# A change to a kernel

A Trainium2 kernel in raw Bass. Each change is traced through the code before it is run; then its result is given, and at the end why.

## The inputs

The reference program's inputs, by name, type and shape:

~~~text
x: float32 [4, 512, 512]
ctx_2048: float32 [4, 64, 512]
mask_BxS2_ik0: int32 [4, 64]
g_xattn: float32 [1]
g_ffn: float32 [1]
L0_xattn_Wq: float32 [512, 512]
L0_xattn_bq: float32 [512]
L0_xattn_Wk: float32 [512, 512]
L0_xattn_bk: float32 [512]
L0_xattn_Wv: float32 [512, 512]
L0_xattn_bv: float32 [512]
L0_xattn_Wo: float32 [512, 512]
L0_xattn_bo: float32 [512]
L0_xattn_ln_gamma: float32 [512]
L0_xattn_ln_beta: float32 [512]
L0_xattn_residual_scale: float32 []
L0_ffn_gate_weight: float32 [8, 512]
L0_ffn_gate_up_proj: float32 [8, 2048, 512]
L0_ffn_down_proj: float32 [8, 512, 1024]
~~~

## The kernel

This version passes the check below. Parts that the changes do not touch are left out, as marked.

~~~python
import concourse.bass as bass
from concourse import mybir
from contextlib import ExitStack
ALU = mybir.AluOpType
ACT = mybir.ActivationFunctionType
AX = mybir.AxisListType
F32 = mybir.dt.float32
F32R = mybir.dt.float32r
I32 = mybir.dt.int32
F16 = mybir.dt.float16
P = 128
H = 512
KC = H // P
NB = 4
S = 512
TT = S // P
NT = NB * TT
TOK = NB * S
T = 64
CT = (NB + 1) * T
NH, HD = 16, 32
PAIRS = NH // 2
E = 8
# ... lines 24 to 29 left out
MAXT = TOK * TOPK // P + E - 1
V_ORDER = (3, 0, 1, 2)
SLOTT = MAXT + 3
EPS = 1e-5
INV_SCALE = float(HD) ** -0.5
CLIP = 50.0 / INV_SCALE
NEG_BIG = -3.0e38
# ... lines 37 to 43 stand in the diff
            return scope.enter_context(nc.sbuf_tensor(name, shape, dt))
        def sem(name):
            return st.enter_context(nc.semaphore(name))
        bank = [st.enter_context(nc.psum_tensor(f"bank{i}", [P, 512], F32)) for i in range(8)]
        h_dram = nc.dram_tensor("h_rows", [TOK + P, HW], F32).ap()
        h_rows = h_dram.rearrange("(n p) d -> n p d", p=P)[:, :, 0:H]
        h_cw = h_dram.rearrange("(n p) d -> p n d", p=P)[:, 0:NT, H:HW]
        pad_cw = h_dram.rearrange("(n p) d -> n p d", p=P)[NT][:, H:HW]
        out_rows = out.rearrange("(n p) d -> n p d", p=P)
# ... lines 53 to 60 stand in the diff
        w_nxt = sb("w_nxt", [P, 1])
        tile_tab = sb("tile_tab", [P, SLOTT, 4], I32)
        n_tiles = sb("n_tiles", [P, 4], I32)
# ... lines 64 to 73 left out
        pa = ExitStack()
        o_un = sb("o_un", [P, KC, S], F32, pa)
        sc = sb("sc", [P, 2, S], F32, pa)
        ex = sb("ex", [P, 2, S], F32, pa)
        o_hi = sb("o_hi", [P, KC, S], F32R, pa)
        o_lo = sb("o_lo", [P, KC, S], F32R, pa)
        dh = sb("dh", [P, TT, H], F32, pa)
        xr = sb("xr", [P, TT, H], F32, pa)
        w_hi = sb("w_hi", [P, 2, KC, H], F32R, pa)
        w_lo = sb("w_lo", [P, 2, KC, H], F32R, pa)
        kvw = ExitStack()
        wk_hi, wk_lo, wv_hi, wv_lo = (sb(n, [P, KC, H], F32R, kvw) for n in ("wk_hi", "wk_lo", "wv_hi", "wv_lo"))
        kvw.close()
        xt_hi = sb("xt_hi", [P, KC, S], F32R, pa)
        xt_lo = sb("xt_lo", [P, KC, S], F32R, pa)
        q_hi = sb("q_hi", [P, KC, S], F32R, pa)
        q_lo = sb("q_lo", [P, KC, S], F32R, pa)
        cts = ExitStack()
        c_hi = sb("c_hi", [P, KC, CT], F32R, cts)
        c_lo = sb("c_lo", [P, KC, CT], F32R, cts)
        cts.close()
        ex_hi = sb("ex_hi", [P, RING, S], F32R, pa)
        ex_lo = sb("ex_lo", [P, RING, S], F32R, pa)
        ht = sb("ht", [P, 2, KC, P], F32, pa)
        k_all = sb("k_all", [P, KC, NB * T], F32, pa)
        crs = ExitStack()
        c_raw = sb("c_raw", [P, KC, CT], F32, crs)
        crs.close()
        v_all = sb("v_all", [P, NB + 1, H], F32, pa)
        kbd_hi = sb("kbd_hi", [P, KC, P], F32R, pa)
# ... lines 104 to 108 left out
        bo_two = sb("bo_two", [P, H], F32R, pa)
        bsel = sb("bsel", [P, 2, KC, 4, HD], F32R, pa)
        ones_s = sb("ones_s", [LO_ROW + NH, KC, 4, HD], F32, pa)
        den = sb("den", [LO_ROW + NH, S // 2], F32, pa)
        rden = sb("rden", [LO_ROW + NH, S // 2], F32, pa)
        r_two = sb("r_two", [P, S // 2], F32R, pa)
# ... lines 115 to 123 stand in the diff
        rs_a = sb("rs_a", [P, TT], F32, pa)
        mn_a = sb("mn_a", [P, TT], F32, pa)
        nm_a = sb("nm_a", [P, TT], F32, pa)
# ... lines 127 to 187 left out
        def f32(ap):
            return ap.bitcast(F32)
        wload = [sem(f"attn_weights{w}_loaded") for w in range(4)]
        cload, xload, rload, crload, setup = (sem(n) for n in
            ("constants_loaded", "x_loaded", "residual_loaded", "context_loaded", "pool_setup"))
        gates_ready, w_hi_done, w_lo_done = sem("gates_ready"), sem("attn_w_hi"), sem("attn_w_lo")
        dset, row_load = sem("vector_setup"), sem("bias_rows_loaded")
# ... lines 195 to 199 left out
        c_h, c_l, kv_mm, kv_sb, k_h, k_l, v_h, v_l = (sem(n) for n in
            ("context_hi", "context_lo", "kv_product", "kv_biased", "k_hi_placed", "k_lo_placed",
             "v_hi_placed", "v_lo_placed"))
        q_mm, q_h, q_l = sem("q_product"), sem("q_hi_done"), sem("q_lo_done")
# ... lines 204 to 214 left out
        bo_done = sem("delta_bias_split")
        h_tr, h_ev, lg_mm, lg_done = (sem(n) for n in ("h_transposed", "h_evacuated", "logits_product", "logits_done"))
        x1_store = [sem(f"x1_tile{t}_stored") for t in range(TT)]
        h_store = [sem(f"h_tile{t}_stored") for t in range(TT)]
        pad_store = sem("pad_rows_stored")
# ... lines 220 to 232 left out
        def product3(eng, psum, a_hi, a_lo, b_hi, b_lo, n=KC, first=True, last=True):
            for k in range(n):
                for j, (a, b) in enumerate(((a_hi, b_hi), (a_hi, b_lo), (a_lo, b_hi))):
                    mm = eng.matmul(psum, a(k), b(k), start=(first and k == 0 and j == 0),
                                    stop=(last and k == n - 1 and j == 2))
            return mm
        k_bank = (bank[0], bank[1], bank[6], bank[7])
        LAST = NB - 1
        tail_bank = (bank[4], bank[5], bank[6], bank[7])
        weight_halves = ((wk_hi[:, :, :], wk_lo[:, :, :]), (wv_hi[:, :, :], wv_lo[:, :, :]),
                         (w_hi[:, 0, :, :], w_lo[:, 0, :, :]), (w_hi[:, 1, :, :], w_lo[:, 1, :, :]))
        def h_bank(t, tail):
            return bank[t if tail else t % 2]
        def v_heads(n, q, g):
            v = v_all[g * T:g * T + T, bass.ds(n + 1 - g, 1), :].rearrange("p o (m a d) -> p (o m) a d", m=KC, a=4)
            return v[:, :, 2 * q + g, :]
        def plain(eng):
# ... lines 250 to 258 stand in the diff
                    wk_load[k - 1] if k else wload[0], 16)
            sp.dma_start(raw[:, 1, :], w_attn[1]).then_inc(wload[1], 16)
            sp.dma_start(xs[:, :, :], x_b[0]).then_inc(xload, 16)
# ... lines 262 to 267 stand in the diff
                    sp.dma_start(out_rows[n * TT + t], xr[:, t, :]).then_inc(x1_store[t], 16)
                    sp.wait_ge(h_done, n * TT + t + 1)
                    sp.dma_start(h_rows[n * TT + t], dh[:, t, :]).then_inc(h_store[t], 16)
            def batch(b, back):
                sp.wait_ge(hs_done, b * TT + TT)
                sp.dma_start(xs[:, :, :], x_b[b + 1]).then_inc(xload, 16)
                if back:
                    stores(b - 1)
                for t in range(TT):
                    sp.wait_ge(x1_store[t], (b + 1) * 16)
                sp.dma_start(xr[:, :, :], x_b[b]).then_inc(rload, 16)
            batch(0, False)
            with sp.Fori(1, LAST) as b:
                batch(b, True)
            stores(LAST - 1)
            sp.wait_ge(o_l, NT)
            sp.wait_ge(o_l2, KC)
            sp.wait_ge(e_l, NB * PAIRS)
            for p in range(2):
                sp.dma_start(raw[:, p, :], w_exp[0, p]).then_inc(raw_in[p], 16)
            sp.wait_ge(d_mm, NT)
            for p in range(2, GU):
                sp.dma_start(raw[:, p, :], w_exp[0, p]).then_inc(raw_in[p], 16)
            stores(LAST)
            for t in range(TT):
                sp.wait_ge(x1_store[t], 16 * (NB + 1))
                sp.wait_ge(h_store[t], 16 * (NB + 1))
            sp.wait_ge(lg_done, TT + NT)
            for p in range(GU, GU + DH):
                sp.dma_start(raw[:, p, :], w_exp[0, p]).then_inc(raw_in[p], 16)
            sp.wait_ge(cw_ready, 1)
            sp.dma_start(h_cw, cw[:, :, :]).then_inc(cw_store, 16)
            sp.wait_ge(gath, 16)
            with sp.Fori(1, E) as e:
                for p in range(GU):
                    sp.wait_ge(gu_split, (e - 1) * GU + p + 1)
                    sp.dma_start(raw[:, p, :], w_exp[e, p]).then_inc(raw_in[p], 16)
                for p in range(DH):
                    sp.wait_ge(dn_split, (e - 1) * DH + p + 1)
                    sp.dma_start(raw[:, GU + p, :], w_exp[e, GU + p]).then_inc(raw_in[GU + p], 16)
        @block.vector
        def _(dve):
            dve.sem_inc(hd_l, 2)
            dve.sem_inc(lg_done, TT)
            dve.wait_ge(crload, 16)
            dve.wait_ge(c_h, 1)
            dve.tensor_tensor(c_lo[:, :, :], c_raw[:, :, :], f32(c_hi[:, :, :]), ALU.subtract).then_inc(c_l, 1)
            def split_weight(w):
                hi, lo = (a.rearrange("p k n -> p (k n)") for a in weight_halves[w])
                dve.wait_ge(w_hi_done, w)
                if w == 3:
                    dve.scalar_tensor_tensor(out=lo, in0=raw[:, w, :], scalar=tg[:, 2:3], in1=f32(hi),
                                             op0=ALU.mult, op1=ALU.subtract).then_inc(w_lo_done, 1)
                else:
                    dve.tensor_tensor(lo, raw[:, w, :], f32(hi), ALU.subtract).then_inc(w_lo_done, 1)
            def ln_statistics(n, tiles=range(TT)):
# ... lines 324 to 337 left out
                dve.tensor_scalar(ve_a[:, :], mv_a[:, :, 1], EPS, None, ALU.add).then_inc(ln_var, 1)
            def x_low(n, k):
                dve.wait_ge(xt_h, n * KC + k + 1)
                dve.tensor_tensor(xt_lo[:, k, :], bank[k % 2][:, :], f32(xt_hi[:, k, :]),
                                  ALU.subtract).then_inc(xt_l, 1)
            def q_low(n, m):
                dve.wait_ge(q_h, n * KC + m + 1)
                dve.scalar_tensor_tensor(out=q_lo[:, m, :], in0=bank[2 + m % 2][:, :], scalar=bcol[:, 0, m:m + 1],
                                         in1=f32(q_hi[:, m, :]), op0=ALU.add, op1=ALU.subtract).then_inc(q_l, 1)
            def k_low(n):
                for g in range(4):
# ... lines 349 to 351 left out
                    dve.tensor_tensor(kbd_lo[r, :, c], k_all[r, :, bass.ds(n * T, T)], f32(kbd_hi[r, :, c]),
                                      ALU.subtract).then_inc(k_l, 1)
            def v_low(n):
                for i in range(4):
                    q, g = i // 2, i % 2
                    r = slice(g * T, g * T + T)
                    dve.wait_ge(v_h, n * 4 + i + 1)
                    dve.tensor_tensor(vbd_lo[r, :, q, 2 * q + g, :], v_heads(n, q, g),
# ... lines 360 to 365 stand in the diff
                dve.wait_ge(r_h, n + 1)
                dve.tensor_tensor(r_two[2 * LO_ROW:3 * LO_ROW + NH, :], rden[:, :], f32(r_two[0:LO_ROW + NH, :]),
                                  ALU.subtract).then_inc(r_l, 1)
            def normalise(n, m):
                dve.wait_ge(r_mm, n * KC + m + 1)
                dve.wait_ge(o_ev, n * KC + m + 1)
                dve.tensor_tensor(o_un[:, m, :], bank[m % 2][:, :], o_un[:, m, :], ALU.mult).then_inc(o_nd, 1)
            def update_and_residual(n, u, r, last=False):
                delta = None if u is None else tail_bank[u] if last else bank[2 + u % 2]
                if r is not None:
                    dve.wait_ge(dgam, n * TT + r + 1)
                    dve.wait_ge(drstd, n * TT + r + 1)
                    if last:
                        dve.wait_ge(last_xb, r + 1)
                        dve.wait_ge(x1_store[r], 16 * NB)
                    else:
                        dve.wait_ge(xb_done, n * TT + r + 1)
                    dve.scalar_tensor_tensor(out=xr[:, r, :], in0=dh[:, r, :], scalar=rs[:, r:r + 1],
                                             in1=(xs if last else xr)[:, r, :],
                                             op0=ALU.mult, op1=ALU.add).then_inc(x1_done, 1)
# ... lines 386 to 394 left out
                if r is not None:
                    dve.wait_ge(hmean, n * TT + r + 1)
                    dve.tensor_scalar(veh[:, r:r + 1], mvh[:, r, 1:2], EPS, None, ALU.add).then_inc(hvar, 1)
                if u is not None:
# ... lines 399 to 402 left out
                    dve.tensor_scalar(ve[:, u:u + 1], mv[:, u, 1:2], EPS, None, ALU.add).then_inc(dvar, 1)
                    dve.wait_ge(h_store[u], (n + 1) * 16)
                    if last:
                        dve.wait_ge(h_tr, (n - 1) * TT + u + 1)
                    dve.scalar_tensor_tensor(out=dh[:, u, :], in0=delta[:, :], scalar=mv[:, u, 0:1],
                                             in1=rows[:, 2, :], op0=ALU.subtract, op1=ALU.mult).then_inc(dgam, 1)
# ... lines 409 to 412 left out
            def clip(b, s, first=False):
                dve.wait_ge(s_mm, b * PAIRS + s + 1)
                if not first:
# ... lines 416 to 433 stand in the diff
                if front and back:
                    x_low(b + 1, 0)
# ... lines 436 to 438 left out
                if front:
# ... lines 440 to 457 left out
                if front:
                    v_low(b + 1)
                    q_low(b + 1, 2)
                    q_low(b + 1, 3)
            for k in range(KC):
                dve.wait_ge(wk_h, k + 1)
                dve.tensor_tensor(wk_lo[:, k, :], raw[:, 0, k * H:(k + 1) * H], f32(wk_hi[:, k, :]),
# ... lines 465 to 471 stand in the diff
            for m in range(KC):
                kb = dve.tensor_scalar(k_all[:, m, :], k_bank[m][:, 0:NB * T], bcol[:, 1, m:m + 1], None, ALU.add)
# ... lines 474 to 484 stand in the diff
            x_low(0, 1)
# ... lines 486 to 495 stand in the diff
            dve.wait_ge(dset, 3)
# ... lines 497 to 515 stand in the diff
                    dve.wait_ge(r_mm, LAST * KC + m + 1)
                    dve.wait_ge(o_ev, NT)
                dve.tensor_tensor(o_un[:, m, cols], tail_bank[m][:, cols], o_un[:, m, cols], ALU.mult).then_inc(o_nd, 1)
            def first_half_low(m):
                dve.wait_ge(o_h, LAST * KC + m + 1)
                dve.tensor_tensor(o_lo[:, m, 0:S // 2], o_un[:, m, 0:S // 2], f32(o_hi[:, m, 0:S // 2]),
                                  ALU.subtract).then_inc(o_l, 1)
# ... lines 523 to 548 left out
            def split_lo(dst, hi, p, done):
                dve.tensor_tensor(dst.rearrange("p k n -> p (k n)"), raw[:, p, :],
                                  f32(hi.rearrange("p k n -> p (k n)")), ALU.subtract).then_inc(done, 1)
# ... lines 552 to 555 left out
            def link(ins):
                step[0] += 1
                ins.then_inc(rt, 1)
# ... lines 559 to 638 left out
            with dve.Fori(0, used) as g:
# ... lines 640 to 642 left out
                def hidden_lo(p):
                    dve.wait_ge(hd_h, g * GU + p + 1)
                    dve.tensor_tensor(hd_lo[:, 2 * p:2 * p + 2, :].rearrange("p k n -> p (k n)"),
                                      bank[4 + p % 2][:, 0:256],
                                      f32(hd_hi[:, 2 * p:2 * p + 2, :].rearrange("p k n -> p (k n)")),
                                      ALU.subtract).then_inc(hd_l, 1)
# ... lines 649 to 656 left out
                for p in range(GU):
                    dve.wait_ge(silu_done, g * GU + p + 1)
                    dve.tensor_tensor(hid[:, p, :], silu[:, p, :], bank[p][:, 256:512], ALU.mult).then_inc(hid_done, 1)
# ... lines 660 to 670 left out
                dve.tensor_tensor(gt_lo[:, :, :].rearrange("p k n -> p (k n)"), bank[6][:, :],
                                  f32(gt_hi[:, :, :].rearrange("p k n -> p (k n)")), ALU.subtract).then_inc(gt_l, 1)
# ... lines 673 to 676 left out
        def _(pool):
            pool.memset(ident[:, :], 0.0).then_inc(setup, 1)
            pool.wait_ge(setup, 1)
            pool.affine_select(out=ident[:, :], in_=ident[:, :], compare_op=ALU.not_equal, fill=1.0,
                               base=0, pattern=[[-1, P]], channel_multiplier=1).then_inc(setup, 1)
            pool.memset(mhalf[:, :], -0.5).then_inc(setup, 1)
            for tile in (kbd_hi, kbd_lo, vbd_hi, vbd_lo, hsel, two_rows, bo_two, bsel, r_two):
                pool.memset(f32(tile[:]), 0.0).then_inc(setup, 1)
            pool.memset(ones_s[:, :, :, :], 1.0).then_inc(setup, 1)
            pool.memset(den[:, :], 1.0).then_inc(setup, 1)
            pool.wait_ge(setup, 14)
            for g in range(2):
                pool.memset(f32(hsel[g * T:g * T + T, NH - 2 + g:NH - 1 + g]), 1.0).then_inc(setup, 1)
            for i, row in enumerate((0, LO_ROW, 2 * LO_ROW, 3 * LO_ROW)):
                pool.wait_ge(setup, 16 + i)
                pool.affine_select(out=bsel[row:row + NH, i % 2, :, :, :], in_=ones_s[0:NH, :, :, :],
                                   compare_op=ALU.is_equal,
                                   fill=0.0, base=0, pattern=[[-4, KC], [-1, 4], [0, HD]],
                                   channel_multiplier=1).then_inc(setup, 1)
# ... lines 696 to 704 stand in the diff
                pool.wait_ge(ln_rstd, n + 1)
                pool.tensor_tensor(nm_a[:, :], mn_a[:, :], rs_a[:, :], ALU.mult).then_inc(ln_bias, 1)
            def o_low(n, m):
                pool.wait_ge(o_h, n * KC + m + 1)
                pool.tensor_tensor(o_lo[:, m, :], o_un[:, m, :], f32(o_hi[:, m, :]), ALU.subtract).then_inc(o_l, 1)
            def add_beta(n, t):
                pool.wait_ge(rload, (n + 1) * 16)
                pool.tensor_tensor(xr[:, t, :], xr[:, t, :], rows[:, 3, :], ALU.add).then_inc(xb_done, 1)
# ... lines 713 to 715 left out
            def inverse_h(n, t):
# ... lines 717 to 720 left out
                pool.tensor_scalar(nmh[:, t:t + 1], mvh[:, t, 0:1], rsh[:, t:t + 1], -1.0,
                                   ALU.mult, ALU.mult).then_inc(hbias, 1)
            def ex_low(b, s):
                pool.wait_ge(e_h, b * PAIRS + s + 1)
                pool.tensor_tensor(ex_lo[:, s % RING, :], ex[:, s % 2, :], f32(ex_hi[:, s % RING, :]),
                                   ALU.subtract).then_inc(e_l, 1)
# ... lines 727 to 757 left out
            pool.wait_ge(setup, 22)
# ... lines 759 to 768 left out
            pattern(pidx[:, :], [[0, 1]], TOK + 1, 1)
# ... lines 770 to 772 left out
            pool.wait_ge(rt_pool, 10)
            pool.affine_select(out=upper[:, :], in_=upper[:, :], compare_op=ALU.is_gt, fill=0.0,
# ... lines 775 to 780 stand in the diff
            batch(0, False, True)
            with pool.Fori(1, LAST) as b:
                batch(b, True, True)
            def last_x_beta(t):
                pool.wait_ge(hs_done, NT)
                pool.tensor_tensor(xs[:, t, :], xs[:, t, :], rows[:, 3, :], ALU.add).then_inc(last_xb, 1)
# ... lines 787 to 800 left out
            for m in range(KC):
                pool.wait_ge(o_h, NT + m + 1)
                pool.tensor_tensor(o_lo[:, m, S // 2:S], o_un[:, m, S // 2:S], f32(o_hi[:, m, S // 2:S]),
                                   ALU.subtract).then_inc(o_l2, 1)
# ... lines 805 to 819 left out
            pool.tensor_tensor(w_oh[:, :, :, :], oh[:, :, :, :], wk[:, :, :].unsqueeze(3).to_broadcast(NE4),
                               ALU.mult).then_inc(rt_pool, 1)
            pool.wait_ge(rt_pool, 13)
            pool.tensor_tensor(cw[:, :, :], w_oh[:, 0, :, :], w_oh[:, 1, :, :], ALU.add).then_inc(cw_ready, 1)
            pool.wait_ge(rt, tile_step[0])
            for t in range(NT):
                pool.tensor_scalar(tok_tile[:, 1, t, :], iota_tile[:, :], tile_f[:, 1, t:t + 1], tok1[:, t:t + 1],
                                   ALU.is_equal, ALU.mult).then_inc(entry_tok, 1)
            pool.wait_ge(slots, 1)
# ... lines 829 to 835 stand in the diff
                                        ).then_inc(gath, 16)
            gather(slot_idx[:, 0:1])
# ... lines 838 to 843 left out
            pool.sem_inc(idx_s, 1)
            pool.wait_ge(tables, 1)
            used = pool.value_load(n_tiles[0:1, 0:1], min_val=1, max_val=MAXT)
            with pool.Fori(0, used) as g:
# ... lines 848 to 860 left out
                pool.indirect_dma_start(out=out[:, :],
                                        out_offset=bass.IndirectOffsetOnAxis(ap=s_idx[:, 0:1], axis=0),
                                        in_=y_sb[:, :], in_offset=None,
                                        compute_op=ALU.add).then_inc(scat, 16)
                pool.wait_ge(scat, g * 16 + 16)
                pool.sem_inc(y_free, 1)
            pool.wait_ge(gath, used * 16 + 32)
            for t in range(TT):
                pool.wait_ge(x1_store[t], 16 * (NB + 1))
# ... lines 870 to 879 stand in the diff
                act.wait_ge(wload[w], 16)
                hi = weight_halves[w][0].rearrange("p k n -> p (k n)")
                if w == 3:
                    act.wait_ge(dset, 1)
# ... lines 884 to 895 left out
            def q_high(n, m):
                act.wait_ge(q_mm, n * KC + m + 1)
                act.activation(q_hi[:, m, :], bank[2 + m % 2][:, :], ACT.Identity,
                               bias=bcol[:, 0, m:m + 1]).then_inc(q_h, 1)
# ... lines 900 to 947 left out
            def batch(b, back, front):
# ... lines 949 to 1012 left out
                if front:
                    q_high(b + 1, 2)
# ... lines 1015 to 1017 left out
                if front:
                    q_high(b + 1, 3)
                if back:
                    keep_logits(b - 1, 3)
# ... lines 1022 to 1043 stand in the diff
                batch(b, True, True)
            def o_high_half(half):
                cols = slice(half * (S // 2), (half + 1) * (S // 2))
                act.wait_ge(d_mm, (LAST - 1 + half) * TT + 2 * (1 - half))
                for m in range(KC):
                    act.wait_ge(o_nd, (LAST + half) * KC + m + 1)
                    act.activation(o_hi[:, m, cols], o_un[:, m, cols], ACT.Copy).then_inc(o_h, 1)
# ... lines 1051 to 1100 left out
            with act.Fori(0, used) as g:
# ... lines 1102 to 1132 left out
                act.activation(w_nxt[:, :], xg[:, bass.ds(expert + last + H, 1)], ACT.Copy).then_inc(w_next, 1)
# ... lines 1134 to 1143 left out
        def _(pe):
            pe.sem_inc(y_ready, 1)
            pe.wait_ge(setup, 2)
            def stay_busy(n, psum):
                for _ in range(n):
                    pe.transpose(psum[:, 0:P], ident[:, :], ident[:, :])
            def x_transposes(n, chunks=range(KC)):
                pe.wait_ge(hs_done, n * TT + TT)
                for k in chunks:
                    if k >= 2:
                        pe.wait_ge(xt_l, n * KC + k - 1)
                    for t in range(TT):
                        tr = pe.transpose(bank[k % 2][:, t * P:(t + 1) * P], hs[:, t, k * P:(k + 1) * P], ident[:, :])
                    tr.then_inc(xt_tr, 1)
            def q_product(n, m):
                if m == 0:
                    pe.wait_ge(xt_l, n * KC + KC)
                product3(pe, bank[2 + m % 2][:, :],
                         lambda k: w_hi[:, 0, k, m * P:(m + 1) * P], lambda k: w_lo[:, 0, k, m * P:(m + 1) * P],
                         lambda k: xt_hi[:, k, :], lambda k: xt_lo[:, k, :]).then_inc(q_mm, 1)
            def scores(b, m):
                pe.wait_ge(q_l, b * KC + m + 1)
                if m == 0:
                    pe.wait_ge(k_l, b * 4 + 4)
                else:
                    pe.wait_ge(s_clip, b * PAIRS + 2 * m)
                for j, (k_, q_) in enumerate(((kbd_hi, q_hi), (kbd_hi, q_lo), (kbd_lo, q_hi))):
                    for half in range(2):
                        r = slice(half * 64, half * 64 + 64)
                        mm = pe.matmul(bank[4 + half][:, :], k_[r, m, :], q_[r, m, :], start=(j == 0), stop=(j == 2))
                        if j == 2:
                            mm.then_inc(s_mm, 1)
            def pv(b, s, back):
                m, j = s // 2, s % 2
                pe.wait_ge(e_l, b * PAIRS + s + 1)
                if s == 0:
                    pe.wait_ge(v_l, b * 4 + 4)
                if j == 0 and (m >= 1 or back):
                    pe.wait_ge(o_ev, b * KC + m)
                if s == 0 and back:
                    pe.wait_ge(den_c, b)
                product3(pe, bank[6][:, :],
                         lambda k: vbd_hi[:, m, j, :, :].rearrange("p a d -> p (a d)"),
                         lambda k: vbd_lo[:, m, j, :, :].rearrange("p a d -> p (a d)"),
                         lambda k: ex_hi[:, s % RING, :], lambda k: ex_lo[:, s % RING, :], n=1, first=(j == 0), last=(j == 1))
                at = NH - 2 - 2 * s
                for a, e_ in enumerate((ex_hi, ex_lo)):
                    mm = pe.matmul(bank[7][:, :], hsel[:, at:at + P], e_[:, s % RING, :],
                                   start=(s == 0 and a == 0), stop=(s == PAIRS - 1 and a == 1))
                mm.then_inc(pair_mm, 1)
            def spread(n, m):
# ... lines 1195 to 1199 left out
                for half in range(2):
                    cols = slice(half * (S // 2), (half + 1) * (S // 2))
                    mm = pe.matmul(bank[m % 2][:, cols], bsel[:, half, m, :, :].rearrange("p a d -> p (a d)"), r_two[:, :],
                                   start=True, stop=True)
                mm.then_inc(r_mm, 1)
            def o_product(n, t):
                if t >= 2:
                    pe.wait_ge(dgam, n * TT + t - 1)
                for k in range(KC):
                    if t == 0:
                        pe.wait_ge(o_l, n * KC + k + 1)
                    mm = product3(pe, bank[2 + t % 2][:, :],
                                  lambda _: o_hi[:, k, t * P:(t + 1) * P], lambda _: o_lo[:, k, t * P:(t + 1) * P],
                                  lambda _: w_hi[:, 1, k, :], lambda _: w_lo[:, 1, k, :],
                                  n=1, first=(k == 0), last=False)
                pe.matmul(bank[2 + t % 2][:, :], two_rows[:, :], bo_two[:, :], start=False, stop=True).then_inc(d_mm, 1)
            def last_spread():
                pe.wait_ge(r_l, NB)
                pe.wait_ge(s_clip, NB * PAIRS)
                pe.wait_ge(o_ev, NT)
                for m in range(KC):
                    for half in range(2):
                        cols = slice(half * (S // 2), (half + 1) * (S // 2))
                        mm = pe.matmul(tail_bank[m][:, cols], bsel[:, half, m, :, :].rearrange("p a d -> p (a d)"), r_two[:, :],
                                       start=True, stop=True)
                    mm.then_inc(r_mm, 1)
            def last_o_product(t):
# ... lines 1227 to 1229 left out
                for k in range(KC):
                    if t == 0:
                        pe.wait_ge(o_l, LAST * KC + k + 1)
                    mm = product3(pe, tail_bank[t][:, :],
                                  lambda _: o_hi[:, k, t * P:(t + 1) * P], lambda _: o_lo[:, k, t * P:(t + 1) * P],
                                  lambda _: w_hi[:, 1, k, :], lambda _: w_lo[:, 1, k, :],
                                  n=1, first=(k == 0), last=False)
                pe.matmul(tail_bank[t][:, :], two_rows[:, :], bo_two[:, :], start=False, stop=True).then_inc(d_mm, 1)
            def h_transposes(n, t, tail=False):
                pe.wait_ge(h_done, n * TT + t + 1)
                if t >= 2 and not tail:
# ... lines 1241 to 1244 left out
            def router(n, t, tail=False):
                pe.wait_ge(h_ev, n * TT + t + 1)
                for k in range(KC):
# ... lines 1248 to 1294 stand in the diff
                        pe.wait_ge(xt_l, b * KC + KC + 3)
                    h_transposes(b - 1, 0)
                pv(b, 6, back)
                if front:
                    if back:
                        pe.wait_ge(dgam, b * TT - 1)
                    q_product(b + 1, 0)
# ... lines 1302 to 1315 left out
                if front:
                    pe.wait_ge(q_l, b * KC + KC + 1)
                    q_product(b + 1, 2)
# ... lines 1319 to 1321 left out
                if front:
                    pe.wait_ge(q_l, b * KC + KC + 2)
# ... lines 1324 to 1330 stand in the diff
                for m in range(KC):
                    mm = product3(pe, k_bank[m][:, 0:NB * T], lambda _: wk_hi[:, k, m * P:(m + 1) * P],
                                  lambda _: wk_lo[:, k, m * P:(m + 1) * P], lambda _: c_hi[:, k, 0:NB * T],
                                  lambda _: c_lo[:, k, 0:NB * T], n=1, first=(k == 0), last=(k == KC - 1))
# ... lines 1335 to 1355 stand in the diff
                batch(b, True, True)
            spread(LAST - 1, 0)
            spread(LAST - 1, 1)
            pv(LAST, 0, True)
            spread(LAST - 1, 2)
            spread(LAST - 1, 3)
            pv(LAST, 1, True)
# ... lines 1363 to 1460 left out
def kernel(x, ctx_2048, mask_BxS2_ik0, g_xattn, g_ffn, L0_xattn_Wq, L0_xattn_bq, L0_xattn_Wk, L0_xattn_bk,
# ... lines 1462 to 1466 left out
    def c(a):
        return np.ascontiguousarray(np.asarray(a))
    def by_rows(w):
        return np.asarray(w).T.reshape(-1, P, w.shape[0]).transpose(1, 0, 2)
    mask = np.tile(np.asarray(mask_BxS2_ik0).T, (2, 1))
    ctx_t = np.asarray(ctx_2048)[[0, 1, 2, 3, 0]].transpose(2, 0, 1).reshape(KC, P, CT).transpose(1, 0, 2)
    w_attn = np.stack([by_rows(w).reshape(P, KC * H) for w in (L0_xattn_Wk, L0_xattn_Wv, L0_xattn_Wq, L0_xattn_Wo)])
    b_cols = np.stack([np.asarray(b).reshape(KC, P).T for b in (L0_xattn_bq, L0_xattn_bk)], axis=1)
# ... lines 1475 to 1485 stand in the diff
        arrays[f"in_{name}"] = c(a)
        aps[name] = nc.dram_tensor(f"in_{name}", a.shape, mybir.dt.from_np(a.dtype), kind="ExternalInput").ap()
    out = nc.dram_tensor("out_rows", [TOK + P, H], F32, kind="ExternalOutput").ap()
    flamingo_gated_block(nc, out=out, **aps)
    r = run_bass_kernel_spmd(nc, [arrays], core_ids=[0])
    return r.results[0]["out_rows"][:TOK].reshape(NB, S, H)
~~~

## The check

Each version is built for the chip and then run in the instruction-level simulator with its race detector on. The run must end, and the outputs must be finite and agree with the reference within bounds. A version can fail by a data race, a semaphore race, a deadlock, NaN or inf, wrong values, a read of memory that it has not written, or a refusal by the build. The simulator fills memory that was never written with NaN and refuses most reads of bytes that still belong to an earlier tile.

## Change 1, to the kernel above

~~~diff
--- before.py
+++ after.py
@@ -37,7 +37,7 @@
 HW = H + E
 LO_ROW = 32
 RING = 4
-def flamingo_gated_block(nc, x, ctx_t, mask, w_attn, b_cols, b_rows, gates, gate_t, w_exp, out):
+def flamingo_gated_block(nc, x, ctx_t, consts, w_attn, b_rows, w_exp, out):
     st = ExitStack()
     with st:
         def sb(name, shape, dt=F32, scope=st):
@@ -53,8 +53,11 @@
         x_b = x.rearrange("(b t p) d -> b p t d", p=P, t=TT)
         ident = sb("ident", [P, P])
         logits = sb("logits", [P, NT, E])
-        gate_w = sb("gate_w", [P, KC, E])
-        gsc = sb("gsc", [P, 3])
+        cst = sb("cst", [P, NB + 2 * KC + 3 + KC * E])
+        mask_sb = cst[:, 0:NB].bitcast(I32)
+        bcol = cst[:, NB:NB + 2 * KC].rearrange("p (a k) -> p a k", a=2)
+        gsc = cst[:, NB + 2 * KC:NB + 2 * KC + 3]
+        gate_w = cst[:, NB + 2 * KC + 3:NB + 2 * KC + 3 + KC * E].rearrange("p (k e) -> p k e", k=KC)
         tg = sb("tg", [P, 3])
         slot_idx = sb("slot_idx", [P, SLOTT], I32)
         w_cur = sb("w_cur", [P, 1])
@@ -115,9 +118,7 @@
         xs = sb("xs", [P, TT, H], F32, pa)
         hs = sb("hs", [P, TT, H], F32, pa)
         rows = sb("rows", [P, 4, H], F32, pa)
-        bcol = sb("bcol", [P, 2, KC], F32, pa)
         lim = sb("lim", [P, NB], F32, pa)
-        mask_sb = sb("mask_sb", [P, NB], I32, pa)
         st_a = sb("st_a", [P, TT, 6], F32, pa)
         mv_a = sb("mv_a", [P, TT, 2], F32, pa)
         ve_a = sb("ve_a", [P, TT], F32, pa)
@@ -250,9 +251,6 @@
             eng.wait_ge(wload[0], 16)
         @block.sync
         def _(sp):
-            for t in range(TT):
-                sp.sem_inc(x1_store[t], 16)
-                sp.sem_inc(h_store[t], 16)
             sp.dma_start(c_raw[:, :, :], ctx_t).then_inc(crload, 16)
             for k in range(KC):
                 sp.dma_start(raw[:, 0, k * H:(k + 1) * H], w_attn[0][:, k * H:(k + 1) * H]).then_inc(
@@ -262,6 +260,9 @@
             sp.dma_start(raw[:, 2, :], w_attn[2]).then_inc(wload[2], 16)
             sp.dma_start(rows[:, :, :], b_rows.partition_broadcast(P)).then_inc(row_load, 16)
             sp.dma_start(raw[:, 3, :], w_attn[3]).then_inc(wload[3], 16)
+            for t in range(TT):
+                sp.sem_inc(x1_store[t], 16)
+                sp.sem_inc(h_store[t], 16)
             def stores(n):
                 for t in range(TT):
                     sp.wait_ge(x1_done, n * TT + t + 1)
@@ -360,6 +361,7 @@
                                       f32(vbd_hi[r, :, q, 2 * q + g, :]), ALU.subtract).then_inc(v_l, 1)
             def invert_sums(n):
                 dve.wait_ge(den_c, n + 1)
+                dve.wait_ge(pad_store, 80)
                 dve.reciprocal(rden[:, :], den[:, :]).then_inc(den_r, 1)
                 dve.wait_ge(den_r, n + 1)
                 dve.tensor_scalar(r_two[0:LO_ROW + NH, :], rden[:, :], 1.0, None, ALU.mult).then_inc(r_h, 1)
@@ -416,18 +418,38 @@
                     dve.wait_ge(s_exp, b * PAIRS + s - 1)
                 dve.tensor_scalar(sc[:, s % 2, :], bank[4 + s % 2][:, :], lim[:, bass.ds(b, 1)], -CLIP,
                                   ALU.min, ALU.max).then_inc(s_clip, 1)
+            def split_bias():
+                dve.wait_ge(dset, 5)
+                dve.wait_ge(setup, 22)
+                dve.tensor_scalar(bo_two[0:1, :], rows[0:1, 1, :], 1.0, None, ALU.mult).then_inc(bo_done, 1)
+                dve.tensor_scalar(bo_two[LO_ROW:LO_ROW + 1, :], rows[LO_ROW:LO_ROW + 1, 1, :], 1.0, None,
+                                  ALU.mult).then_inc(bo_done, 1)
+                dve.wait_ge(bo_done, 2)
+                dve.tensor_tensor(bo_two[LO_ROW:LO_ROW + 1, :], rows[LO_ROW:LO_ROW + 1, 1, :],
+                                  f32(bo_two[LO_ROW:LO_ROW + 1, :]), ALU.subtract).then_inc(bo_done, 1)
+            v_bank = {3: bank[5], 0: bank[2], 1: bank[0], 2: bank[1]}
+            def v_bias(i, places):
+                dve.wait_ge(kv_mm, i + 2)
+                for place in places:
+                    dve.tensor_tensor(v_all[:, place, :], v_bank[V_ORDER[i]][:, :], rows[:, 0, :],
+                                      ALU.add).then_inc(kv_sb, 1)
             def batch(b, back, front):
                 if back:
                     for m in range(KC):
                         normalise(b - 1, m)
                 clip(b, 2)
                 clip(b, 3)
+                if not back:
+                    v_bias(2, (2,))
                 if front:
                     ln_statistics(b + 1)
                 if back:
                     update_and_residual(b - 1, 0, None)
                 clip(b, 4)
                 clip(b, 5)
+                if not back:
+                    v_bias(3, (3,))
+                    split_bias()
                 if back:
                     update_and_residual(b - 1, 1, 0)
                     update_and_residual(b - 1, 2, 1)
@@ -465,7 +487,7 @@
                                   ALU.subtract).then_inc(wk_l, 1)
             split_weight(1)
             ln_statistics(0)
-            dve.wait_ge(cload, 64)
+            dve.wait_ge(cload, 16)
             dve.tensor_scalar(tg[:, 2:3], gsc[:, 2:3], 0.0, 0.3, ALU.max, ALU.min).then_inc(dset, 1)
             dve.tensor_scalar(lim[:, :], mask_sb[:, :], 0.5, 2.0 * CLIP, ALU.is_gt, ALU.mult).then_inc(dset, 1)
             dve.wait_ge(kv_mm, 1)
@@ -474,11 +496,6 @@
                 if m % 2 == 1:
                     kb.then_inc(kv_sb, 1)
             split_weight(2)
-            def v_bias(i, places):
-                dve.wait_ge(kv_mm, i + 2)
-                for place in places:
-                    dve.tensor_tensor(v_all[:, place, :], bank[2 + (place - 1) % NB][:, :], rows[:, 0, :],
-                                      ALU.add).then_inc(kv_sb, 1)
             dve.wait_ge(row_load, 16)
             v_bias(0, (NB, 0))
             x_low(0, 0)
@@ -486,10 +503,8 @@
             v_bias(1, (1,))
             x_low(0, 2)
             x_low(0, 3)
-            v_bias(2, (2,))
             k_low(0)
             v_low(0)
-            v_bias(3, (3,))
             q_low(0, 0)
             dve.wait_ge(dset, 2)
             dve.tensor_scalar(lim[:, :], lim[:, :], -CLIP, None, ALU.add).then_inc(dset, 1)
@@ -497,19 +512,11 @@
             q_low(0, 1)
             clip(0, 0, True)
             clip(0, 1, True)
+            q_low(0, 2)
             dve.wait_ge(gates_ready, 1)
             dve.tensor_scalar(rows[:, 1, :], rows[:, 1, :], tg[:, 2:3], None, ALU.mult).then_inc(dset, 1)
             dve.tensor_scalar(rows[:, 2:4, :], rows[:, 2:4, :], tg[:, 0:1], None, ALU.mult).then_inc(dset, 1)
-            q_low(0, 2)
             q_low(0, 3)
-            dve.wait_ge(dset, 5)
-            dve.wait_ge(setup, 22)
-            dve.tensor_scalar(bo_two[0:1, :], rows[0:1, 1, :], 1.0, None, ALU.mult).then_inc(bo_done, 1)
-            dve.tensor_scalar(bo_two[LO_ROW:LO_ROW + 1, :], rows[LO_ROW:LO_ROW + 1, 1, :], 1.0, None,
-                              ALU.mult).then_inc(bo_done, 1)
-            dve.wait_ge(bo_done, 2)
-            dve.tensor_tensor(bo_two[LO_ROW:LO_ROW + 1, :], rows[LO_ROW:LO_ROW + 1, 1, :],
-                              f32(bo_two[LO_ROW:LO_ROW + 1, :]), ALU.subtract).then_inc(bo_done, 1)
             def normalise_half(half, m):
                 cols = slice(half * (S // 2), (half + 1) * (S // 2))
                 if half == 0:
@@ -696,9 +703,6 @@
             for i, row in enumerate((0, LO_ROW)):
                 pool.wait_ge(setup, 20 + i)
                 pool.memset(f32(two_rows[row:row + 1, :]), 1.0).then_inc(setup, 1)
-            pool.dma_start(out_rows[NT], f32(kbd_hi[:, :, :]).rearrange("p k n -> p (k n)")).then_inc(pad_store, 16)
-            pool.dma_start(h_rows[NT], f32(kbd_hi[:, :, :]).rearrange("p k n -> p (k n)")).then_inc(pad_store, 16)
-            pool.dma_start(pad_cw, f32(kbd_hi[:, 0, 0:E])).then_inc(pad_store, 16)
             def ln_inverse(n):
                 pool.wait_ge(ln_var, n + 1)
                 pool.tensor_tensor(rs_a[:, :], ve_a[:, :], mhalf[:, :], ALU.pow).then_inc(ln_rstd, 1)
@@ -775,6 +779,11 @@
                                base=0, pattern=[[1, P]], channel_multiplier=-1).then_inc(rt_pool, 1)
             pool.affine_select(out=tri[:, :, :], in_=tri[:, :, :], compare_op=ALU.is_ge, fill=0.0,
                                base=0, pattern=[[1, E], [-1, E]], channel_multiplier=0).then_inc(rt_pool, 1)
+            for half in range(2):
+                cols = slice(half * (S // 2), (half + 1) * (S // 2))
+                pool.dma_start(out_rows[NT][:, cols], f32(r_two[:, :])).then_inc(pad_store, 16)
+                pool.dma_start(h_rows[NT][:, cols], f32(r_two[:, :])).then_inc(pad_store, 16)
+            pool.dma_start(pad_cw, f32(r_two[:, 0:E])).then_inc(pad_store, 16)
             pool.wait_ge(dset, 5)
             ex_low(0, 0)
             ex_low(0, 1)
@@ -829,7 +838,7 @@
             for t in range(TT):
                 pool.wait_ge(h_store[t], 16 * (NB + 1))
             pool.wait_ge(cw_store, 16)
-            pool.wait_ge(pad_store, 48)
+            pool.wait_ge(pad_store, 80)
             def gather(rows):
                 pool.indirect_dma_start(out=xg[:, 0:HW], out_offset=None, in_=h_dram[:, :],
                                         in_offset=bass.IndirectOffsetOnAxis(ap=rows, axis=0)
@@ -870,10 +879,6 @@
         @block.scalar
         def _(act):
             act.sem_inc(y_free, 1)
-            act.dma_start(mask_sb[:, :], mask).then_inc(cload, 16)
-            act.dma_start(bcol[:, :, :], b_cols).then_inc(cload, 16)
-            act.dma_start(gsc[:, :], gates.partition_broadcast(P)).then_inc(cload, 16)
-            act.dma_start(gate_w[:, :, :], gate_t).then_inc(cload, 16)
             act.wait_ge(crload, 16)
             act.activation(c_hi[:, :, :], c_raw[:, :, :], ACT.Copy).then_inc(c_h, 1)
             def split_weight(w):
@@ -1022,22 +1027,22 @@
             for k in range(KC):
                 act.wait_ge(wk_load[k - 1] if k else wload[0], 16)
                 act.activation(wk_hi[:, k, :], raw[:, 0, k * H:(k + 1) * H], ACT.Copy).then_inc(wk_h, 1)
+            act.dma_start(cst[:, :], consts).then_inc(cload, 16)
             split_weight(1)
             split_weight(2)
-            act.wait_ge(cload, 64)
+            act.wait_ge(cload, 16)
             act.activation(tg[:, 0:2], gsc[:, 0:2], ACT.Tanh).then_inc(gates_ready, 1)
             normalise_x(0)
             x_high(0)
             act.wait_ge(setup, 22)
-            act.wait_ge(pad_store, 48)
             act.wait_ge(kv_sb, 5)
             k_high(0)
             v_high(0)
             q_high(0, 0)
             q_high(0, 1)
             exp_and_high(0, 0, True)
+            q_high(0, 2)
             exp_and_high(0, 1, True)
-            q_high(0, 2)
             q_high(0, 3)
             batch(0, False, True)
             with act.Fori(1, LAST) as b:
@@ -1248,47 +1253,50 @@
                     mm = pe.matmul(h_bank(t, tail)[:, 0:E], ht[:, t % 2, k, :], gate_w[:, k, :],
                                    start=(k == 0), stop=(k == KC - 1))
                 mm.then_inc(lg_mm, 1)
-            def first_part(b):
-                scores(b, 0)
-                pe.wait_ge(q_l, b * KC + 1)
-                q_product(b, 2)
-                pe.wait_ge(q_l, b * KC + 2)
-                q_product(b, 3)
+            def v_product(n, psum):
+                two = slice(n * T, n * T + 2 * T)
+                product3(pe, psum[:, :], lambda k: c_hi[:, k, two], lambda k: c_lo[:, k, two],
+                         lambda k: wv_hi[:, k, :], lambda k: wv_lo[:, k, :]).then_inc(kv_mm, 1)
+            def first_half(b):
+                pv(b, 0, False)
+                scores(b, 2)
+                v_product(1, bank[0])
+                pv(b, 1, False)
+                pv(b, 2, False)
+                scores(b, 3)
+                v_product(2, bank[1])
+                pv(b, 3, False)
+                pv(b, 4, False)
+                pe.wait_ge(kv_sb, 2 + NB + 1)
+                x_transposes(b + 1, range(0, 2))
+                pv(b, 5, False)
+                x_transposes(b + 1, range(2, KC))
             def batch(b, back, front):
                 if back:
                     spread(b - 1, 0)
                     spread(b - 1, 1)
-                else:
-                    scores(b, 1)
-                pv(b, 0, back)
-                if back:
+                    pv(b, 0, back)
                     spread(b - 1, 2)
                     spread(b - 1, 3)
-                pv(b, 1, back)
-                if back:
+                    pv(b, 1, back)
                     scores(b, 1)
                     pe.wait_ge(q_l, b * KC + 3)
                     o_product(b - 1, 0)
-                else:
-                    scores(b, 2)
-                pv(b, 2, back)
-                if back:
+                    pv(b, 2, back)
                     scores(b, 2)
                     pe.wait_ge(q_l, b * KC + 4)
                     o_product(b - 1, 1)
-                pv(b, 3, back)
-                if back:
+                    pv(b, 3, back)
                     o_product(b - 1, 2)
+                    pv(b, 4, back)
+                    if front:
+                        x_transposes(b + 1, range(0, 2))
+                    scores(b, 3)
+                    pv(b, 5, back)
+                    if front:
+                        x_transposes(b + 1, range(2, KC))
                 else:
-                    scores(b, 3)
-                pv(b, 4, back)
-                if front:
-                    x_transposes(b + 1, range(0, 2))
-                if back:
-                    scores(b, 3)
-                pv(b, 5, back)
-                if front:
-                    x_transposes(b + 1, range(2, KC))
+                    first_half(b)
                 if back:
                     o_product(b - 1, 3)
                     if front:
@@ -1324,7 +1332,7 @@
                     q_product(b + 1, 3)
                 if back:
                     router(b - 1, 3)
-            stay_busy(36, bank[3])
+            stay_busy(30, bank[3])
             pe.wait_ge(c_l, 1)
             for k in range(KC):
                 pe.wait_ge(wk_l, k + 1)
@@ -1335,21 +1343,20 @@
             mm.then_inc(kv_mm, 1)
             pe.wait_ge(setup, 22)
             pe.wait_ge(w_lo_done, 1)
-            for i, n in enumerate(V_ORDER):
-                two = slice(n * T, n * T + 2 * T)
-                product3(pe, bank[2 + n][:, :], lambda k: c_hi[:, k, two], lambda k: c_lo[:, k, two],
-                         lambda k: wv_hi[:, k, :], lambda k: wv_lo[:, k, :]).then_inc(kv_mm, 1)
-                if i >= 2:
-                    if i == 2:
-                        pe.wait_ge(kv_sb, 1)
-                    x_transposes(0, range(2 * i - 4, 2 * i - 2))
+            v_product(3, bank[5])
+            v_product(0, bank[2])
+            pe.wait_ge(kv_sb, 1)
+            x_transposes(0)
             pe.wait_ge(w_lo_done, 2)
             pe.wait_ge(kv_sb, 5)
             q_product(0, 0)
-            pe.wait_ge(kv_sb, 6)
             q_product(0, 1)
-            pe.wait_ge(kv_sb, 2 + NB + 1)
-            first_part(0)
+            scores(0, 0)
+            pe.wait_ge(q_l, 1)
+            q_product(0, 2)
+            scores(0, 1)
+            pe.wait_ge(q_l, 2)
+            q_product(0, 3)
             batch(0, False, True)
             pe.wait_ge(bo_done, 3)
             with pe.Fori(1, LAST) as b:
@@ -1475,11 +1482,12 @@
     b_rows = np.stack([np.asarray(b) for b in (L0_xattn_bv, L0_xattn_bo, L0_xattn_ln_gamma, L0_xattn_ln_beta)])
     gates = np.concatenate([np.asarray(g).reshape(1) for g in (g_xattn, g_ffn, L0_xattn_residual_scale)])
     gate_t = by_rows(L0_ffn_gate_weight)
+    consts = np.concatenate([c(mask).view(np.float32), b_cols.reshape(P, 2 * KC), np.tile(gates, (P, 1)),
+                             gate_t.reshape(P, KC * E)], axis=1)
     gu = np.asarray(L0_ffn_gate_up_proj).reshape(E, 2, GU, 256, KC, P).transpose(0, 2, 5, 4, 1, 3)
     dn = np.asarray(L0_ffn_down_proj).reshape(E, H, DH, 4, P).transpose(0, 2, 4, 3, 1)
     w_exp = np.concatenate([gu.reshape(E, GU, P, PW), dn.reshape(E, DH, P, PW)], axis=1)
-    ins = dict(x=np.asarray(x).reshape(TOK, H), ctx_t=ctx_t, mask=mask, w_attn=w_attn, b_cols=b_cols,
-               b_rows=b_rows, gates=gates, gate_t=gate_t, w_exp=w_exp)
+    ins = dict(x=np.asarray(x).reshape(TOK, H), ctx_t=ctx_t, consts=consts, w_attn=w_attn, b_rows=b_rows, w_exp=w_exp)
     nc = bacc.Bacc("TRN2", target_bir_lowering=False, num_devices=1)
     arrays, aps = {}, {}
     for name, a in ins.items():
~~~

### Trace

1. Inventory, in diff order.
 - Signature: `consts` replaces four inputs. `cst` [P, 4+8+3+32 = 47] replaces `mask_sb`, `bcol`, `gsc`, `gate_w`.
 - SP: the `x1_store`/`h_store` increments move after the loads.
 - `invert_sums` gains `pad_store` ≥ 80.
 - DVE: `split_bias`, `v_bias` and a new `v_bank` map; `v_bias(2)` and `v_bias(3)` move into `batch(0)`; `cload` 64 becomes 16; `q_low(0, 2)` moves up.
 - Pool: pad rows come from `r_two` in five DMAs, placed later; the final wait is 80.
 - ACT: one constants DMA; the `pad_store` wait goes; `q_high(0, 2)` moves up.
 - PE: `v_product`, `first_half`; V products 1 and 2 go to bank 0 and bank 1 inside batch 0; `first_part` is unrolled.
 - Host: `consts` is concatenated.

2. Constants. One DMA gives 16 on `cload`, and both waits ask for 16. Column order in `consts` is mask 4, b_cols 8, gates 3, gate_t 32, which matches the slices 0:4, 4:12, 12:15, 15:47. The DVE wait precedes `tg`, `lim` and the first `bcol` use; the ACT wait precedes Tanh. This closes.

3. Store semaphores. Each still gets its 16 on SP before `stores`, and `batch(0)` waits for 16 on `x1_store[t]`. The order on SP does not deadlock, since the loads printed before it carry no waits.

4. Pad rows. Two halves times two DMAs, plus `pad_cw`, give 5 × 16 = 80. The source `r_two` is zeroed by Pool's `setup` memsets, and Pool has waited for `setup` 22 before. Does DVE overwrite `r_two` while the DMAs read it? `dve.wait_ge(pad_store, 80)` stands before the write to `r_two` in `invert_sums`. The ACT wait that is gone protected `kbd_hi`, which is no longer a DMA source. Closed.

5. `v_bias` counts. `kv_mm`: K product 1, V for n = 3 gives 2, n = 0 gives 3, n = 1 gives 4, n = 2 gives 5. `v_bias(i)` waits for i + 2. `v_bank[V_ORDER[i]]` is 5, 2, 0, 1, agreeing with PE's banks. `kv_sb` goes 2 after K, 4 after `v_bias(0)`, 5, 6, 7. PE's wait for `2 + NB + 1` = 7 before `x_transposes(1, 0..1)` protects banks 0 and 1. `v_low(0)` needs places 1 and 0, which are there at 5. Closed.

6. Are banks 0 and 1 free for the late V products? `x_low(0, k)` reads them, and `q_product(0, 0)` waits for `xt_l` 4 ahead of them on PE. The Trainium skill states that matmuls start and complete in program order, so the banks are free.

7. Are the operands of the late products still there? `v_product(1, bank[0])` reads `wv_hi`, `wv_lo`, `c_hi`, `c_lo`. The allocation lines, untouched by the diff, are `wk_hi, wk_lo, wv_hi, wv_lo = (... kvw)` then `kvw.close()` then `xt_hi`, `xt_lo`, `q_hi`, `q_lo`. Each is 4 × 512 × 4 = 8192 bytes per partition. The freed 32 KiB is the room the next four take, so `q_hi` lies on `wv_hi` and `q_lo` on `wv_lo`. Likewise `c_hi` and `c_lo` (4 × 320 × 4 = 5120 bytes each) are closed before `ex_hi` and `ex_lo` (8192 bytes each): from a common base, `c_hi` is 0–5120, `c_lo` 5120–10240, `ex_hi` 0–8192, `ex_lo` 8192–16384.

8. The old order fits that overlay: the V products all stood ahead of `q_product(0, 0)` and `scores(0, 0)` on PE, so nothing wrote `q_hi` or `ex_hi` until they were done. In the new order, PE runs `q_product(0, 0)`, `q_product(0, 1)`, `scores(0, 0)`, `q_product(0, 2)`, `scores(0, 1)`, `q_product(0, 3)`, `pv(0, 0)`, `scores(0, 2)`, then `v_product(1)`.

9. `q_hi` against `wv_hi`. `q_high(0, 0)` to `q_high(0, 3)` write all of `q_hi`. `scores(0, 2)` waits for `s_clip` 4, which is `clip(0, 3)`, after `q_low(0, 3)` on DVE; that waits for `q_h` 4. So these writes precede `v_product(1)` on every schedule, and the product takes Q for weights. The values of `v_all` places 2 and 3 are wrong with certainty.

10. `ex_hi` against `c_hi`. `v_product(1)` reads columns 64:192; for k = 3 these are bytes 3840 + 256 = 4096 to 4608 of `c_hi`. `ex_hi` slot 2 is bytes 4096–6144, written by ACT for s = 2. What orders the two? ACT's exp for s = 2 needs `clip(0, 2)`, which needs `s_mm` 3 from `scores(0, 1)`. The product's own signal is `kv_mm` 4, first awaited by `v_bias(2)`, which follows `clip(0, 3)` on DVE, and the `s_mm` 3 and 4 that the clips await come from `scores(0, 1)`, before the product, so neither `clip(0, 2)` nor `clip(0, 3)` carries it. Going the other way, PE has waited for `e_l` 1 in `pv(0, 0)` and `s_clip` 4; `e_l` 3, which would show slot 2 written, is awaited only in `pv(0, 2)`, after the product. The ACT body of the exp is not printed, but its input sits behind those clips, and no printed wait joins the two accesses. Slot 3 (6144–8192) lies over bytes of `c_lo`.

11. Remaining places. `v_product(2)` after `scores(0, 3)` meets the same overlay. `split_bias` waits for `dset` 5 and `setup` 22 and its three increments precede PE's `bo_done` 3; PE reaches that wait after batch 0, whose DVE side needs nothing from it. The `first_half` waits follow the DVE order clip 2, clip 3, `v_bias(2)`, clip 4, clip 5, `v_bias(3)`: `scores(0, 3)` needs `s_clip` 6 and `clip(0, 5)` needs `s_mm` 6 from `scores(0, 2)`; `v_bias(2)` needs `v_product(1)`, which precedes `pv(0, 1)`. No cycle appears.

12. Weighing. Two faults come from one move: V products 1 and 2 run after their operands' bytes have been given to `q_hi` and `ex_hi`. Wrong values are certain but would be seen only in the comparison at the end. The unordered pair, ACT writing `ex_hi` slot 2 and PE reading `c_hi`, is met in batch 0 while the race detector is on. A data race is forecast as the first failure, with wrong values behind it.

Verdict before the run: it fails with a data race (chance of passing: 4 in 100).

### Result

The version read memory that it had not written, or went out of bounds.

~~~text
RuntimeError: Attempt to read data for sbuf tensor c_hi (id: 42) accessed memory that's potentially conflicting with
  - ex_hi (line 44, 
~~~

## Trying a fix

Steps 7 and 10 found this fault: the refused read of `c_hi` conflicts with `ex_hi`, as the cut message says. A repair must run both late products before `ex_hi` and step 9's `q_hi` are written. Ahead of `q_product(0, 0)`, waiting for `xt_l` 4, cures both overlays without extra SBUF.

~~~diff
--- before.py
+++ after.py
@@ -1261,9 +1261,7 @@
                 pv(b, 0, False)
                 scores(b, 2)
-                v_product(1, bank[0])
                 pv(b, 1, False)
                 pv(b, 2, False)
                 scores(b, 3)
-                v_product(2, bank[1])
                 pv(b, 3, False)
                 pv(b, 4, False)
@@ -1348,4 +1346,7 @@
             pe.wait_ge(kv_sb, 1)
             x_transposes(0)
+            pe.wait_ge(xt_l, KC)
+            v_product(1, bank[0])
+            v_product(2, bank[1])
             pe.wait_ge(w_lo_done, 2)
             pe.wait_ge(kv_sb, 5)
~~~

The first writes of `q_hi` and `ex_hi` follow `q_mm` 1 and `s_mm` 1, both raised after the moved products on PE. `xt_l` 4 proves banks 0 and 1 read, and `kv_sb` 7 still guards their reuse. `kv_mm` keeps its counts of 4 and 5, and no wait of `v_bias` precedes them in a cycle. The risk left is in lines not printed: ACT's reads of `v_all` places 2 and 3, now written later. Chance of passing: 82 in 100.

The patched version passed the check.

The run confirms that the refused read is gone and that the check finds no other fault in the patched version. It does not show that no fault hid behind the read: the patch removes step 9's at the same time. The patched version was not run on a chip. The text before the patch says that a repair must run both products earlier; that is too strict, since operands with bytes of their own would also keep their values, at the cost of SBUF. The patch cures the overlay by order. It gives up the place of products 1 and 2 inside batch 0, while `v_bias(2)` and `v_bias(3)` stay late. The forecast left ACT's reads of `v_all` open, because their lines are not printed. No run tested the added `xt_l` wait alone.

## Why change 1 failed

A row of `c_hi` per k is 320 × 4 = 1280 bytes, a slot of `ex_hi` 2048, and both tiles start at one base. Columns 64 to 192 are bytes 256–768 for k = 0 and 1536–2048 for k = 1, both in slot 0, and 2816–3328 for k = 2, in slot 1.

`pv(b, 0, False)` stands first on PE. It waits for `e_l` 1, which `ex_low` raises after `e_h` shows slot 0 written. The first matmul of `v_product(1, bank[0])` is therefore likely the refused read. The message shows how the check's refusal applies here: bytes taken over by `ex_hi` may not be read through `c_hi`.

The old loop ran all four V products before `q_product(0, 0)`, so no exponential existed yet. A chip, not run, would by the code's order multiply exponentials as context.

The trace in hindsight. Step 10 found the overlay but tested only k = 3, whose bytes lie in slot 2 and whose read has no ordering with the write. It did not check k = 0, whose bytes 256–768 lie in slot 0, although step 8 lists `pv(0, 0)` before `v_product(1)` and step 10 itself notes the wait for `e_l` 1. That overwrite is ordered and certain, at the first operand.

Step 12 then said that the certain fault "would be seen only in the comparison at the end". The check's text says that the simulator refuses most reads of bytes that still belong to an earlier tile, and the run shows it refusing a read across such an overlay. Ranking a possible race above a certain overlay reversed the order.

Step 9's second fault, `wv_hi` under `q_hi`, follows from the printed allocations, but no run showed it alone. In the patched version both overlays remain in the allocation, and order makes them harmless: the products precede `q_product(0, 0)` on PE, so they precede the first writes of `q_hi` and `ex_hi`. The slot 2 race of step 10 is closed by the same order.

To carry over. When a change moves a read later, find which buffers reuse its operands' bytes after a scope is closed, and test every slice that it reads against their writes. A read that a wait already places after such a write, with its own operand not written again in between, is wrong on every schedule, and this simulator refuses most such reads when it gets there. A read with no ordering to the write is a race and has to be closed too. Which of the two is reported first depends on which the run meets first.
